# A change to a kernel

A Trainium2 kernel in raw Bass. Each change is traced through the code before it is run; then its result is given, and at the end why.

## The inputs

From the reference program:

~~~python
kernel_name = 'mk_decoder_postln_d1_seqx_r4_be45d5'
~~~

The reference program's inputs, by name, type and shape:

~~~text
x: float32 [16, 256, 256]
ctx_1024: float32 [16, 256, 256]
mask_BxS2_bk0: bool [16, 256]
L0_attn_W_in: float32 [2064, 256]
L0_attn_b_in: float32 [2064]
L0_attn_in_ln_w: float32 [256]
L0_attn_in_ln_b: float32 [256]
L0_attn_W_out: float32 [256, 512]
L0_attn_out_ln_w: float32 [256]
L0_attn_out_ln_b: float32 [256]
L0_attn_smear_factor: float32 [16]
L0_attn_log_scale: float32 [16]
L0_xattn_g1: float32 [256]
L0_xattn_b1: float32 [256]
L0_xattn_g2: float32 [256]
L0_xattn_b2: float32 [256]
L0_xattn_Wq: float32 [256, 1024]
L0_xattn_Wkv: float32 [256, 2048]
L0_xattn_Wout: float32 [1024, 256]
L0_ffn_Wr: float32 [256, 8]
L0_ffn_br: float32 [8]
L0_ffn_W1: float32 [8, 256, 1024]
L0_ffn_b1: float32 [8, 1024]
L0_ffn_W2: float32 [8, 1024, 256]
L0_ffn_b2: float32 [8, 256]
~~~

## The kernel

This version passes the check below. Parts that the changes do not touch are left out, as marked.

~~~python
from contextlib import ExitStack
import numpy as np
import concourse.bass as bass
from concourse import mybir
F32 = mybir.dt.float32
F32R = mybir.dt.float32r
U8 = mybir.dt.uint8
I32 = mybir.dt.int32
U32 = mybir.dt.uint32
ALU = mybir.AluOpType
ACT = mybir.ActivationFunctionType
AX_X = mybir.AxisListType.X
P = 128
B, S, D = 16, 256, 256
TC = S // P
KC = D // P
# ... lines 17 to 32 left out
E, F, TOP = 8, 1024, 2
T = B * S
FC = F // P
SLOTS = 256
N_TILES = (T * TOP + E * (SLOTS - 1)) // SLOTS
REGION = T
SPARE = E * REGION
JUNK = SPARE + (N_TILES + 1) * SLOTS
LIST = JUNK + E * REGION + S
SC = SLOTS // P
MAX_TILES = REGION // SLOTS
RING = 3
ROUNDS = N_TILES // RING
assert N_TILES % RING == 0
class Signal:
    def __init__(self, sem, per, start=None):
        self.sem, self.per = sem, per
        self.start = per if start is None else start
    def at(self, b, n):
        return b * self.per + (self.start + n)
def decoder_layer(nc, x, ctx_in, mask, w_in_t, w_out_t, wq, wkv, wout, cols, rows, heads_rows, y_bias, wr,
# ... lines 54 to 58 left out
    with stack:
        def sem(name):
            return stack.enter_context(nc.semaphore(name))
        def sig(name, per, start=None):
            return Signal(sem(name), per, start)
# ... lines 64 to 69 left out
        with ExitStack() as inner:
            def half(name, shape):
# ... lines 72 to 85 left out
def self_phase(nc, sem, sig, x, w_in_t, w_out_t, wq, wkv, wout, wr, cols, rows, heads_rows, y_bias, x1_dram, list_dram,
# ... lines 87 to 90 left out
    PROB_RING, PT_RING = 6, 4
    with ExitStack() as stack:
        def sb(name, shape, dt=F32):
            return stack.enter_context(nc.sbuf_tensor(name, shape, dt))
# ... lines 95 to 190 left out
        def _(sp):
            def rows_of(nb):
                return x[nb].rearrange("(c p) d -> p c d", p=P)
            def pass_wait(s, value):
                sp.wait_ge(s.sem, value)
                sp.sem_inc(passed["sp"], 1)
# ... lines 197 to 226 left out
            sp.dma_start(list_dram[0:JUNK, :].rearrange("(p n) a -> p (n a)", p=P), zero_list[:]).then_inc(list_zeroed, 16)
# ... lines 228 to 236 left out
            with sp.Fori(0, B) as b:
                pass_wait(zx_ready, zx_ready.at(b, 1))
                sp.dma_start(x_raw[:], rows_of((b + 2) % B)).then_inc(x_loaded.sem, 16)
                pass_wait(x_res_ready, x_res_ready.at(b, 1))
                sp.dma_start(x_again[:], rows_of(b)).then_inc(again_loaded.sem, 16)
                spread_early(b)
                pass_wait(x1_ready, x1_ready.at(b, 1))
# ... lines 244 to 251 left out
            for g in range(HPC):
                sp.wait_ge(parts_loaded[g].sem, parts_loaded[g].at(B - 1, parts_loaded[g].per))
        @block.gpsimd
        def _(pool):
# ... lines 256 to 278 left out
            def low_q(b):
                for n in range(2):
# ... lines 281 to 283 left out
                    pool.tensor_tensor(q_lo[:, m, :], q_t[:, m, :], q_hi[:, m, :].bitcast(F32), ALU.subtract).then_inc(q_split.sem, 1)
            def low_k(b):
                for n in range(2):
                    m = slice(2 * n, 2 * n + 2)
                    pool.wait_ge(k_hi_ready.sem, k_hi_ready.at(b, n + 1))
                    pool.tensor_tensor(k_lo[:, m, :], k_t[:, m, :], k_hi[:, m, :].bitcast(F32), ALU.subtract).then_inc(k_split.sem, 1)
# ... lines 290 to 313 left out
        def _(act):
# ... lines 315 to 322 left out
            for k in range(KC):
                nc.scalar.copy(win_hi[:, k, :], win_s[:, k, :]).then_inc(consts_a, 1)
# ... lines 325 to 329 left out
            def exps(b, u):
                act.wait_ge(score_taken.sem, score_taken.at(b, u + 1))
                slot = prob[:, u % PROB_RING, :]
# ... lines 333 to 336 left out
            def take_transposed(b, u):
                act.wait_ge(pt_filled.sem, pt_filled.at(b, u + 1))
                act.wait_ge(av_done.sem, av_done.at(b, u - PT_RING + 1))
                nc.scalar.copy(pt[:, u % PT_RING, :], ptb[u % 2][:, 0:3 * P]).then_inc(pt_taken[u % 2].sem, 1)
            def take_xt(b):
# ... lines 342 to 347 left out
                nc.scalar.copy(xn_hi[:], xn_t[:]).then_inc(xn_hi_ready.sem, 1)
            def take_y(b):
                filled(b, YP)
                taken(nc.scalar.activation(gate_tanh[:], proj[YP % 2][0:HEADS, 0:S], ACT.Tanh, bias=half_by[:, 0:1], scale=0.5), YP)
            def take_q(b, n):
                f = QP + n
                if n == 0:
                    act.wait_ge(q_split.sem, q_split.at(b - 1, 2))
                    for g in range(HPC):
                        act.wait_ge(parts_loaded[g].sem, parts_loaded[g].at(b - 1, parts_loaded[g].per))
# ... lines 358 to 372 left out
            def high_k(b, n):
                f = KP + n
                act.wait_ge(proj_taken[f % 2].sem, proj_taken[f % 2].at(b, f // 2 + 1))
                nc.scalar.copy(k_hi[:, 2 * n:2 * n + 2, :], k_t[:, 2 * n:2 * n + 2, :]).then_inc(k_hi_ready.sem, 1)
# ... lines 377 to 391 left out
                def part(b):
                    filled(b, WO + c)
                    act.wait_ge(out_used.sem, out_used.at(b - 1, 1))
                    taken(nc.scalar.copy(out_s[:, c, :], proj[(WO + c) % 2][:, 0:D]), WO + c)
# ... lines 396 to 406 left out
            for s in (exp_ready, *pt_taken):
                act.sem_inc(s.sem, s.per)
# ... lines 409 to 425 left out
        def _(dve):
# ... lines 427 to 450 left out
            for k in range(KC):
                dve.wait_ge(consts_a, 2 + k + 1)
                dve.tensor_tensor(win_lo[:, k, :], win_s[:, k, :], win_hi[:, k, :].bitcast(F32), ALU.subtract).then_inc(consts_v, 1)
# ... lines 454 to 456 left out
            for s in (residual_ready, x1_ready, x1_stored, out_used, score_taken, rden_ready, prob_ready):
                dve.sem_inc(s.sem, s.per)
# ... lines 459 to 476 left out
            def low_x(b):
                dve.wait_ge(xn_hi_ready.sem, xn_hi_ready.at(b, 1))
                dve.tensor_tensor(xn_lo[:], xn_t[:], xn_hi[:].bitcast(F32), ALU.subtract).then_inc(xn_split.sem, 1)
            def forget_gates(b):
# ... lines 481 to 485 left out
                for g in range(HPC):
                    dve.wait_ge(parts_loaded[g].sem, parts_loaded[g].at(b - 1, parts_loaded[g].per))
                dve.tensor_copy(pos_parts[0:HEADS, :], pos[:]).then_inc(pos_steps.sem, 1)
                dve.wait_ge(pos_steps.sem, pos_steps.at(b, 3))
                dve.tensor_tensor(pos_parts[32:32 + HEADS, :], pos[:], pos_parts[0:HEADS, :].bitcast(F32),
                                  ALU.subtract).then_inc(pos_steps.sem, 1)
# ... lines 492 to 523 left out
            def masked_scores(b, u):
                apart(pt_filled, pt_filled.at(b, u - PROB_RING + 1))
                apart(score_filled, score_filled.at(b, u + 1))
                slot, bank = prob[:, u % PROB_RING, :], score[u % 2]
# ... lines 528 to 534 left out
            def probabilities(b, u):
                dve.wait_ge(rden_ready.sem, rden_ready.at(b, u + 1))
                slot = prob[:, u % PROB_RING, :]
# ... lines 538 to 594 left out
        def _(pe):
# ... lines 596 to 643 left out
            def scores(b, u):
                g, m = divmod(u, EC)
                pe.wait_ge(score_taken.sem, score_taken.at(b, u - 1))
                if m == 0:
                    pe.wait_ge(parts_loaded[g].sem, parts_loaded[g].at(b - 1, parts_loaded[g].per))
# ... lines 649 to 672 left out
                def part(b):
                    pe.wait_ge(gated.sem, gated.at(b, 2))
                    bk_ = free(b, WO + c)
                    full(project(bk_[:, 0:D], lambda k: gated_t[:, k, c * P:(c + 1) * P], lambda k: wo[:, k, :], EC))
# ... lines 677 to 718 left out
def cross_phase(nc, sem, sig, ctx_in, mask, x1_dram, x2_dram, list_dram, ident, vx, pt, wq_s, wkv_s, wox, wr_s, col, row,
# ... lines 720 to 728 left out
    PROB_RING = 6
    QUADS = HEADS // 4
    with ExitStack() as stack:
        def sb(name, shape, dt=F32):
            return stack.enter_context(nc.sbuf_tensor("x_" + name, shape, dt))
        def bank(name):
            return stack.enter_context(nc.psum_tensor("x_" + name, [P, 512], F32))
        def signal(name, per, start=None):
# ... lines 737 to 739 left out
        before = sb("before", [P, P])
# ... lines 741 to 840 left out
        def _(sp):
            x1_rows, x2_rows = (a.rearrange("(b c p) d -> b p c d", c=TC, p=P) for a in (x1_dram, x2_dram))
            def pass_wait(s, value):
                sp.wait_ge(s.sem, value)
                sp.sem_inc(passed["sp"], 1)
# ... lines 846 to 855 left out
            with sp.Fori(0, B) as b:
                pass_wait(mask_ready, mask_ready.at(b - 1, 1))
                sp.dma_start(mask_raw[:], mask[(b + 1) % B].broadcast_to([P, S // 4])).then_inc(mask_loaded.sem, 16)
                pass_wait(zlat_ready, zlat_ready.at(b, 1))
                sp.dma_start(x1_raw[:], x1_rows[(b + 3) % (B + 1)]).then_inc(x1_loaded.sem, 16)
                pass_wait(zctx_ready, zctx_ready.at(b, 1))
                sp.dma_start(ctx_raw[:], context_of((b + 2) % B)).then_inc(ctx_loaded.sem, 16)
                pass_wait(x2_ready, x2_ready.at(b, 1))
# ... lines 864 to 872 left out
        def _(pool):
# ... lines 874 to 877 left out
            pool.iota(expert_i[:], pattern=[[1, E]], base=0, channel_multiplier=0).then_inc(consts, 1)
            pool.iota(token_i[:], pattern=[[P, TC]], base=-S, channel_multiplier=1).then_inc(consts, 1)
# ... lines 880 to 891 left out
            def low_keys(b):
                for n in range(2):
                    keys = slice(n * S, (n + 1) * S)
                    pool.wait_ge(keys_hi_ready.sem, keys_hi_ready.at(b, n + 1))
                    pool.tensor_tensor(keys_lo[:, :, keys], keys_t[n], keys_hi[:, :, keys].bitcast(F32),
                                       ALU.subtract).then_inc(keys_split.sem, 1)
# ... lines 898 to 901 left out
            def low_part(b, n):
                pool.wait_ge(high_ready.sem, high_ready.at(b, n + 1))
                lows_over(b, n)
                pool.tensor_tensor(part_of(n, q_lo, k_lo), whole_of(n), part_of(n, q_hi, k_hi).bitcast(F32),
                                   ALU.subtract).then_inc(low_ready.sem, 1)
            def scatter(b):
# ... lines 908 to 920 left out
                pool.wait_ge(scattered.sem, scattered.at(b, scattered.per))
                pool.sem_inc(scatter_over.sem, 1)
            for s in (scatter_over, token_steps):
                pool.sem_inc(s.sem, s.per)
# ... lines 925 to 948 left out
        def _(act):
# ... lines 950 to 953 left out
            def exps(b, u):
                act.wait_ge(score_taken.sem, score_taken.at(b, u + 1))
                slot = prob[:, u % PROB_RING, :]
                nc.scalar.activation(slot, slot, ACT.Exp, bias=low[:, u:u + 1], scale=-1.0,
                                     accum_out=den[:, u:u + 1]).then_inc(exp_ready.sem, 1)
            def take_transposed(b, u):
                act.wait_ge(pt_filled.sem, pt_filled.at(b, u + 1))
                act.wait_ge(av_done.sem, av_done.at(b, u // 4 - 1))
                nc.scalar.copy(pt[:, u % PX_RING, :], ptb[u % 2][:, :]).then_inc(pt_taken[u % 2].sem, 1)
            def take_values(b, m):
# ... lines 964 to 966 left out
                nc.scalar.copy(ox_t[:, m, :], av[m % 2][:, 0:S]).then_inc(av_taken[m % 2].sem, 1)
# ... lines 968 to 973 left out
            def take_keys_t(b, f, w, bias, n):
# ... lines 975 to 981 left out
                nc.scalar.copy(keys_hi[:, :, keys], keys_t[n]).then_inc(keys_hi_ready.sem, 1)
# ... lines 983 to 986 left out
            def high_part(b, n):
# ... lines 988 to 991 left out
                nc.scalar.copy(part_of(n, q_hi, k_hi), whole_of(n)).then_inc(high_ready.sem, 1)
# ... lines 993 to 997 left out
            def part(n):
                return lambda b: high_part(b, n)
            def v_part(fills, n, half):
                return lambda b: take_v(b, fills[n], n, half)
            for s in (exp_ready, margin_tanh_ready, *pt_taken, *av_taken):
                act.sem_inc(s.sem, s.per)
            act.wait_ge(consts, N_CONSTS)
            for hi, w in weights:
                nc.scalar.copy(hi, w).then_inc(weights_hi, 1)
# ... lines 1007 to 1034 left out
        def _(dve):
# ... lines 1036 to 1043 left out
            dve.memset(junk_off[:], float(JUNK)).then_inc(consts_v, 1)
# ... lines 1045 to 1047 left out
            dve.tensor_scalar(next_free[:], expert_no[:], float(REGION), float(JUNK), ALU.mult, ALU.add).then_inc(consts_v, 1)
# ... lines 1049 to 1051 left out
            for s in (residual_ready, x2_ready, x2_stored, score_taken, prob_ready, rden_ready, route_steps, margin_steps,
                      margin_ready, either_ready, slot_ready):
                dve.sem_inc(s.sem, s.per)
# ... lines 1055 to 1069 left out
            def input_normalised(b):
                for ln, n, z, raw, ready in ((LN_LAT, 1, zlat, x1_raw, zlat_ready), (LN_CTX, 0, zctx, ctx_raw, zctx_ready)):
                    dve.wait_ge(rstd_ready[ln].sem, rstd_ready[ln].at(b, NTH[ln]))
                    if not isinstance(b, int):
# ... lines 1074 to 1091 left out
            def take_part(b, n):
                f = KQ[n]
                if not (isinstance(b, int) and n < WHOLES):
# ... lines 1095 to 1097 left out
            def take_v(b, f, n, half):
                filled(b, f)
                last = (b, XC // 2) if half == 0 else (b - 1, XC)
                dve.wait_ge(av_done.sem, av_done.at(*last))
                taken(dve.tensor_copy(vx[:, n, 512 * half:512 * (half + 1)], proj[f % 2][:, :]), f)
            def spread_mask(b):
                dve.wait_ge(mask_loaded.sem, mask_loaded.at(b, 16))
                dve.wait_ge(score_taken.sem, score_taken.at(b, UNITS))
                dve.tensor_scalar(mask_add[:, 0:S], mask_raw[:].bitcast(U8), 1.0, -MASKED, ALU.subtract, ALU.mult).then_inc(mask_ready.sem, 1)
# ... lines 1107 to 1116 left out
            def probabilities(b, h):
                dve.wait_ge(rden_ready.sem, rden_ready.at(b, h + 1))
                for u in (2 * h, 2 * h + 1):
                    slot = prob[:, u % PROB_RING, :]
                    ins = dve.tensor_scalar(slot, slot, rden[:, u:u + 1], None, ALU.mult)
                ins.then_inc(prob_ready.sem, 1)
            def best_two(b):
# ... lines 1124 to 1147 left out
                dve.tensor_tensor(margin[:], best[:, :, 0], best[:, :, 1], ALU.subtract).then_inc(margin_ready.sem, 1)
                dve.tensor_tensor(either[:], chosen[:, :, 0, :], chosen[:, :, 1, :], ALU.add).then_inc(either_ready.sem, 1)
            def list_places(b):
# ... lines 1151 to 1162 left out
                dve.tensor_scalar(next_free[:], next_free[:], junk_off[:, 0:1], None, ALU.subtract)
# ... lines 1164 to 1170 left out
            def part(n):
                return lambda b: take_part(b, n)
            def v_part(fills, n, half):
                return lambda b: take_v(b, fills[n], n, half)
# ... lines 1175 to 1179 left out
            for n, ((hi, w), lo) in enumerate(zip(weights, weights_lo)):
                dve.wait_ge(weights_hi, n + 1)
                dve.tensor_tensor(lo, w, hi.bitcast(F32), ALU.subtract).then_inc(weights_split, 1)
# ... lines 1183 to 1191 left out
            with dve.Fori(0, B) as b:
# ... lines 1193 to 1206 left out
            dve.tensor_tensor(counts[:], next_free[:], expert_base[:], ALU.subtract).then_inc(counts_ready, 1)
        @block.tensor
        def _(pe):
# ... lines 1210 to 1251 left out
            def keys_of(b, f, n):
                if f == 0:
                    pe.wait_ge(keys_split.sem, keys_split.at(b, n + 1))
                chunk_pair(b, KQ[3 * f + n], (wkv_hi, wkv_lo), 2 * f * P, slice(n * S, (n + 1) * S))
            def queries(b, f):
                chunk_pair(b, KQ[3 * f + 2], (wq_hi, wq_lo), 2 * f * P, slice(S, N_KEYS))
            def values_of(b, fills, n, half):
                bk_ = free(b, fills[n])
                cols = slice(INNER + 512 * half, INNER + 512 * (half + 1))
# ... lines 1261 to 1284 left out
            def scores(b, i):
# ... lines 1286 to 1290 left out
                tokens = slice(c * P, (c + 1) * P)
                for a, z in ((0, 0), (1, 0), (0, 1)):
                    for o in range(2):
                        rows = slice(DH_X * o, DH_X * (o + 1))
# ... lines 1295 to 1325 left out
            def v_parts(fills, half):
                return [lambda b, n=n: values_of(b, fills, n, half) for n in range(NC)]
# ... lines 1328 to 1332 left out
            first, second = v_parts(V0, 0), v_parts(V1, 1)
# ... lines 1334 to 1337 left out
            for f in range(LT + 1, FILLS):
                if f in KQ:
                    kq[KQ.index(f)](-1)
                elif f in V0:
                    first[V0.index(f)](-1)
# ... lines 1343 to 1347 left out
            before_ = {1: second[1], 2: second[2], 4: last_values_and_context, 5: latents_transposed, 6: x2_transposed,
                       8: kq[1], 9: kq[2], 10: kq[3], 11: kq[4], 12: kq[6], 13: kq[7], 14: kq[8], 15: kq[9], 16: kq[10],
                       17: kq[11], 18: first[3]}
            after_ = {0: second[0], 1: output, 6: kq[0], 7: logits, 9: prefixes, 11: kq[5], 13: first[0], 15: first[1],
                      17: first[2]}
            scores(0, 0)
            with pe.Fori(0, B) as b:
# ... lines 1355 to 1370 left out
                    rest[f](B)
                else:
                    skip(B, f)
# ... lines 1374 to 1379 stand in the diff
        def bank(name):
            return stack.enter_context(nc.psum_tensor(name, [P, 512], F32))
        def sig(name, per, start=None):
            return Signal(sem(name), per, RING * per if start is None else start)
        tile_i = sb("tile_i", [P, N_TILES], I32)
        tile_no = sb("tile_no", [P, N_TILES])
# ... lines 1386 to 1391 left out
        is_past = sb("is_past", [P, N_TILES, E])
        past_tiles = sb("past_tiles", [P, N_TILES, E])
        expert_f = sb("expert_f", [P, N_TILES])
        first_f = sb("first_f", [P, N_TILES])
        expert_rows_f = sb("expert_rows_f", [P, N_TILES])
        tile_base = sb("tile_base", [P, N_TILES], I32)
        tile_expert = sb("tile_expert", [P, N_TILES], I32)
# ... lines 1399 to 1406 left out
        w1_half, w2_half = ([slice(n * size // HALVES, (n + 1) * size // HALVES) for n in range(HALVES)] for size in (KC, FC))
        w1_s = sb("w1_s", [P, KC, F])
        w2_s = sb("w2_s", [P, FC, D])
        w1_lo = [sb(f"w1_lo{i}", [P, KC, F], F32R) for i in range(RING)]
        w2_lo = [sb(f"w2_lo{i}", [P, FC, D], F32R) for i in range(RING)]
        b1_s = [sb(f"b1_s{i}", [P, FC]) for i in range(RING)]
        b2_s = [sb(f"b2_s{i}", [P, D]) for i in range(RING)]
        w1_hi = [sb(f"w1_hi{i}", [P, KC, F], F32R) for i in range(RING)]
        w2_hi = [sb(f"w2_hi{i}", [P, FC, D], F32R) for i in range(RING)]
        tokens = [sb(f"tokens{i}", [P, SC], I32) for i in range(RING)]
# ... lines 1417 to 1425 stand in the diff
        xb = [sb(f"xb{q}", [P, TC, D]) for q in range(2)]
        half_sum = sb("half_sum", [P, TC, D])
        res3 = sb("res3", [P, TC, D])
# ... lines 1429 to 1434 left out
        h_bank = [bank(f"h_bank{i}") for i in range(FC // 2)]
# ... lines 1436 to 1439 left out
        w1_loaded = [sig(f"w1_loaded{n}", 16, 0) for n in range(HALVES)]
        w2_loaded = [sig(f"w2_loaded{n}", 16, 0) for n in range(HALVES)]
        b1_loaded = [sig(f"b1_loaded{i}", 16, 0) for i in range(RING)]
        b2_loaded = [sig(f"b2_loaded{i}", 16, 0) for i in range(RING)]
        tokens_loaded = [sig(f"tokens_loaded{i}", 16, 0) for i in range(RING)]
        gathered = [sig(f"gathered{i}", 16 * SC, 0) for i in range(RING)]
        y_stored = [Signal(sem(f"y_stored{i}"), 16, 16) for i in range(RING)]
        xt_filled, xt_taken = sig("xt_filled", 1), sig("xt_taken", 1)
        h_filled, h_taken = sig("h_filled", FC // 2), sig("h_taken", FC // 2)
        y_filled, y_taken = sig("y_filled", 1), sig("y_taken", 1)
        xg_hi_ready, w1_hi_ready, w2_hi_ready = sig("xg_hi_ready", 1, 0), sig("w1_hi_ready", HALVES, 0), sig("w2_hi_ready", HALVES, 0)
        w1_split, w2_split = sig("w1_split", HALVES, 0), sig("w2_split", HALVES, 0)
        h_hi_ready, h_split = sig("h_hi_ready", FC // 2, 0), sig("h_split", FC // 2, 0)
# ... lines 1453 to 1455 left out
        out_stored = [Signal(sem(f"out_stored{q}"), 16, 16) for q in range(2)]
        sum_steps = Signal(sem("sum_steps"), 3, 6)
        stats3 = Signal(sem("stats3"), 1, 2)
# ... lines 1459 to 1464 stand in the diff
            def pass_wait(s, value):
# ... lines 1466 to 1514 stand in the diff
                if not isinstance(r, int):
                    pass_wait(sum_steps, sum_steps.at(b - 2, 2))
                sp.dma_start(xb[q][:], x2_rows[b + 1]).then_inc(xb_loaded[q].sem, 16)
            def store_out(r, q):
                b = 2 * r + q
                pass_wait(ob_ready, ob_ready.at(b, 1))
# ... lines 1521 to 1523 left out
            with sp.Fori(1, B // 2) as r:
# ... lines 1525 to 1532 left out
        def _(pool):
            pool.iota(tile_i[:], pattern=[[1, N_TILES]], base=0, channel_multiplier=0).then_inc(consts, 1)
            pool.iota(bound_i[:], pattern=[[SLOTS, MAX_TILES]], base=0, channel_multiplier=0).then_inc(consts, 1)
            pool.memset(half_e[:], -0.5).then_inc(consts, 1)
            pool.iota(region_i[:], pattern=[[REGION, E]], base=0, channel_multiplier=0).then_inc(consts, 1)
            pool.wait_ge(consts, 4)
            pool.tensor_copy(region[:], region_i[:]).then_inc(consts, 1)
            pool.tensor_copy(tile_no[:], tile_i[:]).then_inc(consts, 1)
# ... lines 1541 to 1573 stand in the diff
                b = 2 * r + q
                pool.wait_ge(slots_ready.sem, slots_ready.at(b, 1))
                pool.sem_inc(passed["pool"], 1)
                pool.wait_ge(sum_steps.sem, sum_steps.at(b - 2, 2))
                pool.sem_inc(passed["pool"], 1)
                for c in range(TC):
                    for j in range(TOP):
                        pool.indirect_dma_start(yb[q][:, c, j, :], None, y_dram, bass.IndirectOffsetOnAxis(
# ... lines 1582 to 1589 left out
            with pool.Fori(0, B // 2 - 1) as r:
# ... lines 1591 to 1594 left out
            rows(B // 2 - 1, 1)
            reciprocal_root(B - 2)
            reciprocal_root(B - 1)
# ... lines 1598 to 1643 stand in the diff
                dve.wait_ge(s.sem, value)
                dve.sem_inc(passed["dve"], 1)
            def step(ins, n):
# ... lines 1647 to 1654 left out
            step(dve.tensor_tensor(is_past[:], tile_no[:].unsqueeze(2).broadcast_to([P, N_TILES, E]),
                                   last_tile[:].unsqueeze(1).broadcast_to([P, N_TILES, E]), ALU.is_ge), 4)
            step(dve.tensor_tensor(past_tiles[:], is_past[:], tiles_of[:].unsqueeze(1).broadcast_to([P, N_TILES, E]),
# ... lines 1658 to 1661 left out
            step(dve.tensor_tensor(first_f[:], tile_no[:], first_f[:], ALU.subtract), 8)
            dve.tensor_scalar(tile_expert[:], expert_f[:], float(E - 1), None, ALU.min)
            step(dve.scalar_tensor_tensor(out=expert_rows_f[:], in0=first_f[:], scalar=float(SLOTS), in1=expert_rows_f[:],
                                          op0=ALU.mult, op1=ALU.add), 9)
            dve.tensor_copy(tile_base[:], expert_rows_f[:]).then_inc(plan, 1)
            own = slots[:, 1:B + 1, :, :].rearrange("p b c j -> p (b c j)")
            dve.memset(closing[:, 0:1], 0.0)
            dve.tensor_scalar(closing[:, 1:E], tiles_of[:, 0:E - 1], float(SLOTS), float(REGION), ALU.mult, ALU.subtract)
            step(dve.tensor_tensor(in_region[:], own.unsqueeze(2).broadcast_to([P, B * TC * TOP, E]),
                                   region[:].unsqueeze(1).broadcast_to([P, B * TC * TOP, E]), ALU.is_ge), 11)
            step(dve.tensor_tensor(gaps[:], in_region[:], closing[:].unsqueeze(1).broadcast_to([P, B * TC * TOP, E]),
                                   ALU.mult), 12)
            step(dve.tensor_reduce(gap[:], gaps[:], AX_X, ALU.add), 13)
# ... lines 1675 to 1731 stand in the diff
                                row_no[:, bass.ds(b, 1), :, :].rearrange("p o c j -> p (o c) j")).then_inc(slots_ready.sem, 1)
            def combine(r, q, last=False):
                b = 2 * r + q
                g = gates[:, b + 1, :, :] if isinstance(b, int) else gates[:, bass.ds(b + 1, 1), :, :].rearrange("p o c j -> p (o c) j")
                dve.wait_ge(xb_loaded[q].sem, xb_loaded[q].at(r, 16))
                dve.wait_ge(rows_back[q].sem, rows_back[q].at(r, rows_back[q].per))
# ... lines 1738 to 1758 left out
                for c in range(TC):
                    ins = dve.tensor_scalar(ob[q][:, c, :], res3[:, c, :], mv3[:, c, 0:1], rstd3[:, c:c + 1],
                                            ALU.subtract, ALU.mult)
# ... lines 1762 to 1764 left out
            with dve.Fori(0, B // 2 - 1) as r:
# ... lines 1766 to 1768 left out
                combine(B // 2 - 1, q, last=True)
        @block.tensor
        def _(pe):
# ... lines 1772 to 1780 stand in the diff
                        ins = transpose(xt_bank[:, k * SLOTS + c * P:k * SLOTS + (c + 1) * P],
# ... lines 1782 to 1789 stand in the diff
                for m in range(FC // 2):
                    pe.wait_ge(h_taken.sem, h_taken.at(t - 1, m + 1))
                    for n in range(2):
                        f = 2 * m + n
                        for k in range(KC):
                            for a, z in part_pairs:
# ... lines 1796 to 1804 stand in the diff
                    for f in range(FC):
                        if c == 0 and f % 2 == 0:
                            pe.wait_ge(h_split.sem, h_split.at(t, f // 2 + 1))
                        for a, z in part_pairs:
# ... lines 1809 to 1825 stand in the diff
    def a(name):
        return np.asarray(inputs[name])
    def by_partition(v):
# ... lines 1829 to 1832 left out
    arrays = {
# ... lines 1834 to 1851 left out
        "b1": a("L0_ffn_b1").reshape(E, FC, P).transpose(0, 2, 1),
# ... lines 1853 to 1862 left out
~~~

## The check

Each version is built for the chip and then run in the instruction-level simulator with its race detector on. The run must end, and the outputs must be finite and agree with the reference within bounds. A version can fail by a data race, a semaphore race, a deadlock, NaN or inf, wrong values, a read of memory that it has not written, or a refusal by the build. The simulator fills memory that was never written with NaN and refuses most reads of bytes that still belong to an earlier tile.

## Change 1, to the kernel above

~~~diff
--- before.py
+++ after.py
@@ -1374,6 +1374,9 @@
 def expert_phase(nc, sem, w1, b1, w2, b2, x2_dram, list_dram, out, ident, gates, slots, counts):
     y_dram = nc.dram_tensor("expert_rows", (N_TILES * SLOTS, D), F32).ap()
     HALVES = 2
+    H_RING = 2
+    AHEAD = 4
+    PAIR_ROUNDS = (N_TILES - AHEAD) // (RING * H_RING)
     with ExitStack() as stack:
         def sb(name, shape, dt=F32):
             return stack.enter_context(nc.sbuf_tensor(name, shape, dt))
@@ -1417,9 +1420,9 @@
         xg = [sb(f"xg{i}", [P, SC, D]) for i in range(RING)]
         xg_hi = [sb(f"xg_hi{i}", [P, KC, SLOTS], F32R) for i in range(RING)]
         xg_lo = [sb(f"xg_lo{i}", [P, KC, SLOTS], F32R) for i in range(RING)]
-        h_lo = sb("h_lo", [P, FC, SLOTS], F32R)
-        h_t = sb("h_t", [P, FC, SLOTS])
-        h_hi = sb("h_hi", [P, FC, SLOTS], F32R)
+        h_t = [sb(f"h_t{q}", [P, 2, SLOTS]) for q in range(2)]
+        h_hi = [sb(f"h_hi{q}", [P, FC, SLOTS], F32R) for q in range(H_RING)]
+        h_lo = [sb(f"h_lo{q}", [P, FC, SLOTS], F32R) for q in range(H_RING)]
         y_s = [sb(f"y_s{i}", [P, SC, D]) for i in range(RING)]
         own_slots = [sb(f"own_slots{q}", [P, TC, TOP], I32) for q in range(2)]
         yb = [sb(f"yb{q}", [P, TC, TOP, D]) for q in range(2)]
@@ -1459,6 +1462,21 @@
         var3_ready, rstd3_ready = Signal(sem("var3_ready"), 1, 2), Signal(sem("rstd3_ready"), 1, 2)
         ob_ready = Signal(sem("ob_ready"), 1, 2)
         N_PLAN = 10
+        class Tile:
+            def __init__(self, r, n):
+                self.r, self.n = r, n
+                self.t, self.turn = r * (RING * H_RING) + n, r * H_RING + n // RING
+                self.slot, self.half = n % RING, n % H_RING
+            def ahead(self, k):
+                return Tile(self.r, self.n + k)
+            def exists(self):
+                return not isinstance(self.t, int) or 0 <= self.t < N_TILES
+        def tiles_of_rounds(eng, first, body):
+            with eng.Fori(first, PAIR_ROUNDS) as r:
+                for n in range(RING * H_RING):
+                    body(Tile(r, n))
+            for n in range(PAIR_ROUNDS * RING * H_RING, N_TILES):
+                body(Tile(0, n))
         block = stack.enter_context(nc.Block())
         @block.sync
         def _(sp):
@@ -1466,49 +1484,64 @@
                 if not (isinstance(value, int) and value <= 0):
                     sp.wait_ge(s.sem, value)
                     sp.sem_inc(passed["sp"], 1)
-            def load_tokens(r, i):
-                base = sp.value_load(tile_base[0:1, bass.ds(r * RING + i, 1)], min_val=0, max_val=JUNK - SLOTS)
-                pass_wait(gathered[i], gathered[i].at(r, 0))
+            def load_tokens(tile):
+                t, i = tile.t, tile.slot
+                base = sp.value_load(tile_base[0:1, bass.ds(t, 1)], min_val=0, max_val=JUNK - SLOTS)
+                pass_wait(gathered[i], gathered[i].at(tile.turn - 1, gathered[i].per))
                 sp.dma_start(tokens[i][:], list_dram[bass.ds(base, SLOTS), :].rearrange("(p c) a -> p (c a)", p=P)).then_inc(tokens_loaded[i].sem, 16)
-            def load_w1(r, i):
-                t = r * RING + i
+            def load_w1(tile):
+                t, i = tile.t, tile.slot
                 e = sp.value_load(tile_expert[0:1, bass.ds(t, 1)], min_val=0, max_val=E - 1)
                 for n, part in enumerate(w1_half):
                     pass_wait(w1_split, w1_split.at(t - 1, n + 1))
                     sp.dma_start(w1_s[:, part, :], w1[e].rearrange("(k p) f -> p k f", p=P)[:, part, :]).then_inc(w1_loaded[n].sem, 16)
+            def load_b1(tile):
+                t, i = tile.t, tile.slot
+                e = sp.value_load(tile_expert[0:1, bass.ds(t, 1)], min_val=0, max_val=E - 1)
+                pass_wait(h_taken, h_taken.at(t - RING, FC // 2))
                 sp.dma_start(b1_s[i][:], b1[e]).then_inc(b1_loaded[i].sem, 16)
-            def load_w2(r, i):
-                t = r * RING + i
+            def load_w2(tile):
+                t, i = tile.t, tile.slot
                 e = sp.value_load(tile_expert[0:1, bass.ds(t, 1)], min_val=0, max_val=E - 1)
                 for n, part in enumerate(w2_half):
                     pass_wait(w2_split, w2_split.at(t - 1, n + 1))
                     sp.dma_start(w2_s[:, part, :], w2[e].rearrange("(k p) d -> p k d", p=P)[:, part, :]).then_inc(w2_loaded[n].sem, 16)
+            def load_b2(tile):
+                t, i = tile.t, tile.slot
+                e = sp.value_load(tile_expert[0:1, bass.ds(t, 1)], min_val=0, max_val=E - 1)
                 pass_wait(y_taken, y_taken.at(t - RING, 1))
                 sp.dma_start(b2_s[i][:], b2[e].broadcast_to([P, D])).then_inc(b2_loaded[i].sem, 16)
-            def load(r, i):
-                if not (isinstance(r, int) and r * RING + i == N_TILES - 1):
-                    load_tokens(r + (i + 1) // RING, (i + 1) % RING)
-                    load_w1(r + (i + 1) // RING, (i + 1) % RING)
-                load_w2(r, i)
-            def store(r, i):
-                t = r * RING + i
+            def store(tile):
+                t, i = tile.t, tile.slot
                 pass_wait(y_taken, y_taken.at(t, 1))
                 sp.dma_start(y_dram.rearrange("(t p c) d -> t p c d", p=P, c=SC)[t], y_s[i][:]).then_inc(y_stored[i].sem, 16)
+            def period(tile):
+                if tile.ahead(4).exists():
+                    load_tokens(tile.ahead(4))
+                if tile.ahead(-1).exists():
+                    store(tile.ahead(-1))
+                if tile.ahead(2).exists():
+                    load_b2(tile.ahead(2))
+                if tile.ahead(3).exists():
+                    load_b1(tile.ahead(3))
+                if tile.ahead(4).exists():
+                    load_w1(tile.ahead(4))
+                if tile.ahead(3).exists():
+                    load_w2(tile.ahead(3))
             sp.wait_ge(plan, N_PLAN)
-            load_tokens(0, 0)
-            load_w1(0, 0)
-            for i in range(RING):
-                load(0, i)
-            store(0, 0)
-            def load_and_store(r):
-                for i in range(RING):
-                    load(r, i)
-                    store(r - 1 + (i + 1) // RING, (i + 1) % RING)
-            with sp.Fori(1, ROUNDS - 1) as r:
-                load_and_store(r)
-            load_and_store(ROUNDS - 1)
-            for i in range(1, RING):
-                store(ROUNDS - 1, i)
+            for n in range(RING):
+                load_tokens(Tile(0, n))
+                load_w1(Tile(0, n))
+                load_b1(Tile(0, n))
+                load_w2(Tile(0, n))
+                if n < 2:
+                    load_b2(Tile(0, n))
+            load_tokens(Tile(0, RING))
+            load_w1(Tile(0, RING))
+            for n in range(RING * H_RING):
+                period(Tile(0, n))
+            tiles_of_rounds(sp, 1, period)
+            store(Tile(0, N_TILES - 1))
             x2_rows, out_rows = (a.rearrange("(b c p) d -> b p c d", c=TC, p=P) for a in (x2_dram, out))
             def load_x2(r, q):
                 b = 2 * r + q
@@ -1541,33 +1574,34 @@
             pool.tensor_copy(bound[:], bound_i[:]).then_inc(consts, 1)
             pool.sem_inc(var3_ready.sem, var3_ready.start)
             pool.sem_inc(rstd3_ready.sem, rstd3_ready.start)
-            def gather(r, i):
-                t = r * RING + i
-                pool.wait_ge(tokens_loaded[i].sem, tokens_loaded[i].at(r, 16))
+            def gather(tile):
+                t, i = tile.t, tile.slot
+                pool.wait_ge(tokens_loaded[i].sem, tokens_loaded[i].at(tile.turn, 16))
                 pool.sem_inc(passed["pool"], 1)
                 pool.wait_ge(xt_filled.sem, xt_filled.at(t - RING, 1))
                 pool.sem_inc(passed["pool"], 1)
                 for c in range(SC):
                     pool.indirect_dma_start(xg[i][:, c, :], None, x2_dram, bass.IndirectOffsetOnAxis(
                         ap=tokens[i][:, c:c + 1].bitcast(U32), axis=0)).then_inc(gathered[i].sem, 16)
-            def low_w2(r, i):
-                t = r * RING + i
-                for n, part in enumerate(w2_half):
-                    pool.wait_ge(w2_hi_ready.sem, w2_hi_ready.at(t, n + 1))
-                    pool.tensor_tensor(w2_lo[i][:, part, :], w2_s[:, part, :], w2_hi[i][:, part, :].bitcast(F32),
-                                       ALU.subtract).then_inc(w2_split.sem, 1)
-            def ahead(part, r, i, n):
-                part(r + (i + n) // RING, (i + n) % RING)
-            gather(0, 0)
-            gather(0, 1)
-            low_w2(0, 0)
-            with pool.Fori(0, ROUNDS - 1) as r:
-                for i in range(RING):
-                    ahead(gather, r, i, 2)
-                    ahead(low_w2, r, i, 1)
-            gather(ROUNDS - 1, 2)
-            low_w2(ROUNDS - 1, 1)
-            low_w2(ROUNDS - 1, 2)
+            def low_w2(tile, n):
+                t, i = tile.t, tile.slot
+                pool.wait_ge(w2_hi_ready.sem, w2_hi_ready.at(t, n + 1))
+                pool.tensor_tensor(w2_lo[i][:, w2_half[n], :], w2_s[:, w2_half[n], :], w2_hi[i][:, w2_half[n], :].bitcast(F32),
+                                  ALU.subtract).then_inc(w2_split.sem, 1)
+            def period(tile):
+                if tile.ahead(RING).exists():
+                    gather(tile.ahead(RING))
+                if tile.ahead(2).exists():
+                    for n in range(HALVES):
+                        low_w2(tile.ahead(2), n)
+            for n in range(RING):
+                gather(Tile(0, n))
+            for tile in (Tile(0, 0), Tile(0, 1)):
+                for n in range(HALVES):
+                    low_w2(tile, n)
+            for n in range(RING * H_RING):
+                period(Tile(0, n))
+            tiles_of_rounds(pool, 1, period)
             for i in range(RING):
                 pool.wait_ge(y_stored[i].sem, y_stored[i].at(ROUNDS, 0))
             def rows(r, q):
@@ -1598,46 +1632,48 @@
         @block.scalar
         def _(act):
             act.sem_inc(h_taken.sem, h_taken.start)
-            def gelus(r, i):
-                t = r * RING + i
-                act.wait_ge(b1_loaded[i].sem, b1_loaded[i].at(r, 16))
-                act.wait_ge(y_filled.sem, y_filled.at(t - 1, 1))
+            def gelus(tile):
+                t, i, q = tile.t, tile.slot, tile.half
+                act.wait_ge(b1_loaded[i].sem, b1_loaded[i].at(tile.turn, 16))
+                act.wait_ge(y_filled.sem, y_filled.at(t - H_RING, 1))
                 for m in range(FC // 2):
+                    if not (isinstance(t, int) and 4 * t + m < 2):
+                        act.wait_ge(h_split.sem, h_split.at(t, m - 1))
                     act.wait_ge(h_filled.sem, h_filled.at(t, m + 1))
                     for n in range(2):
                         f = 2 * m + n
-                        ins = nc.scalar.activation(h_t[:, f, :], h_bank[m][:, n * SLOTS:(n + 1) * SLOTS], ACT.Gelu,
+                        ins = nc.scalar.activation(h_t[m % 2][:, n, :], h_bank[m][:, n * SLOTS:(n + 1) * SLOTS], ACT.Gelu,
                                                    bias=b1_s[i][:, f:f + 1])
                     ins.then_inc(h_taken.sem, 1)
                     act.wait_ge(h_taken.sem, h_taken.at(t, m + 1))
-                    nc.scalar.copy(h_hi[:, 2 * m:2 * m + 2, :], h_t[:, 2 * m:2 * m + 2, :]).then_inc(h_hi_ready.sem, 1)
-            def high_rows(r, i):
-                t = r * RING + i
+                    nc.scalar.copy(h_hi[q][:, 2 * m:2 * m + 2, :], h_t[m % 2][:]).then_inc(h_hi_ready.sem, 1)
+            def high_rows(tile):
+                t, i = tile.t, tile.slot
                 act.wait_ge(xt_filled.sem, xt_filled.at(t, 1))
                 act.wait_ge(h_filled.sem, h_filled.at(t - RING, FC // 2))
                 nc.scalar.copy(xg_hi[i][:].rearrange("p k s -> p (k s)"), xt_bank[:, :]).then_inc(xg_hi_ready.sem, 1)
-            def high_w1(r, i):
-                t = r * RING + i
+            def high_w1(tile):
+                t, i = tile.t, tile.slot
                 act.wait_ge(h_filled.sem, h_filled.at(t - RING, FC // 2))
                 for n, part in enumerate(w1_half):
                     act.wait_ge(w1_loaded[n].sem, w1_loaded[n].at(t, 16))
                     nc.scalar.copy(w1_hi[i][:, part, :], w1_s[:, part, :]).then_inc(w1_hi_ready.sem, 1)
-            def ahead(part, r, i, n):
-                part(r + (i + n) // RING, (i + n) % RING)
-            high_rows(0, 0)
-            high_w1(0, 0)
-            high_w1(0, 1)
-            with act.Fori(0, ROUNDS - 1) as r:
-                for i in range(RING):
-                    gelus(r, i)
-                    ahead(high_rows, r, i, 1)
-                    ahead(high_w1, r, i, 2)
-            gelus(ROUNDS - 1, 0)
-            high_rows(ROUNDS - 1, 1)
-            high_w1(ROUNDS - 1, 2)
-            gelus(ROUNDS - 1, 1)
-            high_rows(ROUNDS - 1, 2)
-            gelus(ROUNDS - 1, 2)
+            def period(tile):
+                if tile.ahead(3).exists():
+                    high_w1(tile.ahead(3))
+                if tile.ahead(1).exists():
+                    gelus(tile.ahead(1))
+                if tile.ahead(2).exists():
+                    high_rows(tile.ahead(2))
+            high_w1(Tile(0, 0))
+            high_rows(Tile(0, 0))
+            high_w1(Tile(0, 1))
+            gelus(Tile(0, 0))
+            high_rows(Tile(0, 1))
+            high_w1(Tile(0, 2))
+            for n in range(RING * H_RING):
+                period(Tile(0, n))
+            tiles_of_rounds(act, 1, period)
         @block.vector
         def _(dve):
             def apart(s, value):
@@ -1675,57 +1711,63 @@
             step(dve.tensor_tensor(row_no[:].rearrange("p b c j -> p (b c j)"), own, gap[:], ALU.add), 14)
             for s in (xt_taken, y_taken, slots_ready, sum_steps, stats3, ob_ready, *y_stored, *out_stored):
                 dve.sem_inc(s.sem, s.start)
-            def low_rows(r, i):
-                t = r * RING + i
+            def low_rows(tile):
+                t, i = tile.t, tile.slot
                 dve.wait_ge(xg_hi_ready.sem, xg_hi_ready.at(t, 1))
                 dve.tensor_tensor(xg_lo[i][:].rearrange("p k s -> p (k s)"), xt_bank[:, :],
                                   xg_hi[i][:].bitcast(F32).rearrange("p k s -> p (k s)"), ALU.subtract).then_inc(xt_taken.sem, 1)
-            def high_w2(r, i):
-                t = r * RING + i
+            def high_w2(tile, n):
+                t, i = tile.t, tile.slot
                 dve.wait_ge(y_filled.sem, y_filled.at(t - RING, 1))
-                for n, part in enumerate(w2_half):
-                    dve.wait_ge(w2_loaded[n].sem, w2_loaded[n].at(t, 16))
-                    dve.tensor_copy(w2_hi[i][:, part, :], w2_s[:, part, :]).then_inc(w2_hi_ready.sem, 1)
-            def low_w1(r, i):
-                t = r * RING + i
+                dve.wait_ge(w2_loaded[n].sem, w2_loaded[n].at(t, 16))
+                dve.tensor_copy(w2_hi[i][:, w2_half[n], :], w2_s[:, w2_half[n], :]).then_inc(w2_hi_ready.sem, 1)
+            def low_w1(tile):
+                t, i = tile.t, tile.slot
                 for n, part in enumerate(w1_half):
                     dve.wait_ge(w1_hi_ready.sem, w1_hi_ready.at(t, n + 1))
                     dve.tensor_tensor(w1_lo[i][:, part, :], w1_s[:, part, :], w1_hi[i][:, part, :].bitcast(F32),
                                       ALU.subtract).then_inc(w1_split.sem, 1)
-            def low_hidden(r, i):
-                t = r * RING + i
-                for m in range(FC // 2):
-                    f = slice(2 * m, 2 * m + 2)
-                    dve.wait_ge(h_hi_ready.sem, h_hi_ready.at(t, m + 1))
-                    dve.tensor_tensor(h_lo[:, f, :], h_t[:, f, :], h_hi[:, f, :].bitcast(F32), ALU.subtract).then_inc(h_split.sem, 1)
-            def take_y(r, i):
-                t = r * RING + i
-                dve.wait_ge(b2_loaded[i].sem, b2_loaded[i].at(r, 16))
-                dve.wait_ge(y_stored[i].sem, y_stored[i].at(r, 0))
+            def low_hidden(tile, m):
+                t, q = tile.t, tile.half
+                f = slice(2 * m, 2 * m + 2)
+                dve.wait_ge(h_hi_ready.sem, h_hi_ready.at(t, m + 1))
+                dve.tensor_tensor(h_lo[q][:, f, :], h_t[m % 2][:], h_hi[q][:, f, :].bitcast(F32), ALU.subtract).then_inc(h_split.sem, 1)
+            def take_y(tile):
+                t, i = tile.t, tile.slot
+                dve.wait_ge(b2_loaded[i].sem, b2_loaded[i].at(tile.turn, 16))
+                dve.wait_ge(y_stored[i].sem, y_stored[i].at(tile.turn, 0))
                 dve.wait_ge(y_filled.sem, y_filled.at(t, 1))
                 dve.tensor_tensor(y_s[i][:], y_bank[i][:, :].rearrange("p (c d) -> p c d", c=SC),
                                   b2_s[i][:].unsqueeze(1).broadcast_to([P, SC, D]), ALU.add).then_inc(y_taken.sem, 1)
-            def ahead(part, r, i, n):
-                part(r + (i + n) // RING, (i + n) % RING)
-            low_w1(0, 0)
-            low_rows(0, 0)
-            high_w2(0, 0)
-            low_w1(0, 1)
-            with dve.Fori(0, ROUNDS - 1) as r:
-                for i in range(RING):
-                    low_hidden(r, i)
-                    ahead(low_rows, r, i, 1)
-                    ahead(high_w2, r, i, 1)
-                    ahead(low_w1, r, i, 2)
-                    take_y(r, i)
-            for i in range(RING):
-                low_hidden(ROUNDS - 1, i)
-                if i + 1 < RING:
-                    low_rows(ROUNDS - 1, i + 1)
-                    high_w2(ROUNDS - 1, i + 1)
-                if i + 2 < RING:
-                    low_w1(ROUNDS - 1, i + 2)
-                take_y(ROUNDS - 1, i)
+            def period(tile):
+                if tile.ahead(-1).exists():
+                    take_y(tile.ahead(-1))
+                if tile.ahead(3).exists():
+                    low_w1(tile.ahead(3))
+                for m in range(FC // 2):
+                    if tile.ahead(2).exists():
+                        if m % 2 == 0:
+                            high_w2(tile.ahead(2), m // 2)
+                    if tile.ahead(1).exists():
+                        low_hidden(tile.ahead(1), m)
+                if tile.ahead(2).exists():
+                    low_rows(tile.ahead(2))
+            low_w1(Tile(0, 0))
+            low_rows(Tile(0, 0))
+            low_w1(Tile(0, 1))
+            for m in range(FC // 2):
+                if m % 2 == 0:
+                    high_w2(Tile(0, 0), m // 2)
+                low_hidden(Tile(0, 0), m)
+            low_rows(Tile(0, 1))
+            low_w1(Tile(0, 2))
+            for m in range(FC // 2):
+                if m % 2 == 0:
+                    high_w2(Tile(0, 1), m // 2)
+            for n in range(RING * H_RING):
+                period(Tile(0, n))
+            tiles_of_rounds(dve, 1, period)
+            take_y(Tile(0, N_TILES - 1))
             def places(r, q):
                 b = 2 * r + q
                 dve.tensor_copy(own_slots[q][:], row_no[:, b, :, :] if isinstance(b, int) else
@@ -1772,9 +1814,9 @@
             for s in (xt_filled, h_filled, y_filled):
                 pe.sem_inc(s.sem, s.start)
             matmul, transpose = nc.tensor.matmul, nc.tensor.transpose
-            def rows_transposed(r, i):
-                t = r * RING + i
-                pe.wait_ge(gathered[i].sem, gathered[i].at(r, gathered[i].per))
+            def rows_transposed(tile):
+                t, i = tile.t, tile.slot
+                pe.wait_ge(gathered[i].sem, gathered[i].at(tile.turn, gathered[i].per))
                 pe.wait_ge(xt_taken.sem, xt_taken.at(t - 1, 1))
                 for k in range(KC):
                     for c in range(SC):
@@ -1782,8 +1824,8 @@
                                         xg[i][:, c, k * P:(k + 1) * P], ident[:])
                 ins.then_inc(xt_filled.sem, 1)
             part_pairs = ((0, 0), (0, 1), (1, 0))
-            def first_product(r, i):
-                t = r * RING + i
+            def first_product(tile):
+                t, i = tile.t, tile.slot
                 w, xs = (w1_hi[i], w1_lo[i]), (xg_hi[i], xg_lo[i])
                 pe.wait_ge(w1_split.sem, w1_split.at(t, HALVES))
                 pe.wait_ge(xt_taken.sem, xt_taken.at(t, 1))
@@ -1796,9 +1838,9 @@
                                 ins = matmul(h_bank[m][:, n * SLOTS:(n + 1) * SLOTS], w[a][:, k, f * P:(f + 1) * P],
                                              xs[z][:, k, :], start=(k == 0 and a + z == 0), stop=(k == KC - 1 and a == 1))
                     ins.then_inc(h_filled.sem, 1)
-            def second_product(r, i):
-                t = r * RING + i
-                h, w = (h_hi, h_lo), (w2_hi[i], w2_lo[i])
+            def second_product(tile):
+                t, i, q = tile.t, tile.slot, tile.half
+                h, w = (h_hi[q], h_lo[q]), (w2_hi[i], w2_lo[i])
                 pe.wait_ge(w2_split.sem, w2_split.at(t, HALVES))
                 pe.wait_ge(y_taken.sem, y_taken.at(t - RING, 1))
                 for c in range(SC):
@@ -1809,17 +1851,16 @@
                             ins = matmul(y_bank[i][:, c * D:(c + 1) * D], h[a][:, f, c * P:(c + 1) * P], w[z][:, f, :],
                                          start=(f == 0 and a + z == 0), stop=(f == FC - 1 and a == 1))
                 ins.then_inc(y_filled.sem, 1)
-            rows_transposed(0, 0)
-            with pe.Fori(0, ROUNDS - 1) as r:
-                for i in range(RING):
-                    first_product(r, i)
-                    rows_transposed(r + (i + 1) // RING, (i + 1) % RING)
-                    second_product(r, i)
-            for i in range(RING):
-                first_product(ROUNDS - 1, i)
-                if i + 1 < RING:
-                    rows_transposed(ROUNDS - 1, i + 1)
-                second_product(ROUNDS - 1, i)
+            def period(tile):
+                if tile.ahead(1).exists():
+                    first_product(tile.ahead(1))
+                if tile.ahead(2).exists():
+                    rows_transposed(tile.ahead(2))
+                second_product(tile)
+            rows_transposed(Tile(0, 0))
+            first_product(Tile(0, 0))
+            rows_transposed(Tile(0, 1))
+            tiles_of_rounds(pe, 0, period)
 def kernel(**inputs):
     from concourse import bacc
     from concourse.bass_utils import run_bass_kernel_spmd
~~~

### Trace

1. The diff, hunk by hunk.
- Constants: `H_RING = 2`, `AHEAD = 4`, `PAIR_ROUNDS`.
- Buffers: `h_t` becomes two [P, 2, SLOTS] tiles; `h_hi` and `h_lo` become two [P, FC, SLOTS] tiles each.
- `Tile` and `tiles_of_rounds` replace the (r, i) indexing.
- SP: loads of tokens, w1, b1, w2, b2 and the store are reordered; `tokens_loaded`, `gathered`, `w1_split`, `w2_split`, `h_taken`, `y_taken` are touched.
- Pool: `gather` now runs three tiles ahead; `low_w2` is split by half.
- ACT: `gelus` waits on `h_split` and on `y_filled` of t - 2; the order of `high_w1`, `high_rows` and `gelus` changes.
- DVE: `high_w2` and `low_hidden` are interleaved per m; `take_y` moves to the start of the next period.
- PE: `first_product` of t + 1 goes before `second_product` of t.

2. Constants. T = 16 * 256 = 4096, so N_TILES = (8192 + 8 * 255) // 256 = 10232 // 256 = 39. ROUNDS = 13 and the assertion holds. PAIR_ROUNDS = 35 // 6 = 5, so loops cover tiles to 29 and the tail covers 30 to 38. The furthest index in a loop is r = 4, n = 5, plus 4: tile 33, below 39. In the tail `exists()` compares integers, so nothing past 38 is touched.

3. `Tile` arithmetic. For r = 1, n = 0, `ahead(-1)` gives t = 5, turn = 2 + (-1 // 3) = 1, slot = -1 % 3 = 2, half 1. Tile 5 is turn 1, slot 2, half 1, which agrees. For n = 5 plus 4, turn = 2r + 3 and t = 6r + 9, which also agrees.

4. Space. Growth is 36 KiB against 24 KiB, 12 KiB more. Visible expert buffers in bytes: w1_s and w2_s 16384; four weight rings 98304; b1 and b2 3168; xg, xg_hi, xg_lo 18432; h 36864; y_s 6144; yb 8192; xb 4096; half_sum and res3 4096; own_slots and tokens 56; plan tiles 3588. That is 199324. Some declarations are left out (`ob`, `in_region`, `gaps` among them); at their used shapes these three add about 8192, giving 207516 against about 208 KiB = 212992. The complete total cannot be formed from the printed lines, but they show no overflow.

5. `h_t` reuse. Does the two-deep `h_t` get overwritten early? Unit u = 4t + m writes `h_t[m % 2]`, last read by unit u - 2. `act.wait_ge(h_split.sem, h_split.at(t, m - 1))` asks for 4t + m - 1 splits, so units 0 to u - 2 are finished. For t = 1, m = 0 this is 3, covering unit 2. The guard skips units 0 and 1 only. The earlier ACT copy's read is also covered, since the split waits on `h_hi_ready`.

6. `h_hi`/`h_lo` reuse. Tile t takes the half of tile t - 2. `y_filled.at(t - H_RING, 1)` waits for that tile's second product; for t = 0 it is -2 + 3 + 1 = 2, met by the start of 3. The DVE write to `h_lo` follows through `h_hi_ready`.

7. Start-up on SP. The prologue runs `load_tokens`, `load_w1`, `load_b1`, `load_w2`, then `load_b2` for n < 2.
- n = 0: `gathered[0].at(-1, 32)` = 0, skipped. `w1_split.at(-1, 1)` and `.at(-1, 2)` are -1 and 0, skipped. `h_taken.at(-3, 4)` = -12 + 12 + 4 = 4, met by the start of 12. `w2_split` at -1 is skipped. `y_taken.at(-3, 1)` = 1, met by the start.
- n = 1: tokens 1 issue; `load_w1` waits for `w1_split` 1 and 2; `h_taken` 8 is met; `load_w2` waits for `w2_split.at(0, 1)` = 1 and then `.at(0, 2)` = 2.
- n = 2: only after those waits does SP reach `load_tokens(Tile(0, 2))`.

8. Is `w1_split` 2 reachable? ACT's `high_w1(Tile(0, 0))` needs `w1_loaded` 16, issued in n = 0, and DVE's `low_w1(Tile(0, 0))` follows. Yes; SP proceeds to the `w2_split` wait.

9. Who raises `w2_split`? It starts at 0, is absent from the printed lists of start increments, and its printed increment is `ALU.subtract).then_inc(w2_split.sem, 1)` in Pool's `low_w2`. Pool's order is:
`for n in range(RING): gather(Tile(0, n))`, then `for tile in (Tile(0, 0), Tile(0, 1)):` with `low_w2(tile, n)`.
So all three gathers stand ahead of `low_w2` of tile 0 in Pool's stream.

10. Can Pool pass the third gather? `gather(Tile(0, 2))` runs `pool.wait_ge(tokens_loaded[i].sem, tokens_loaded[i].at(tile.turn, 16))` with i = 2, turn 0: value 0 * 16 + 0 + 16 = 16 on `tokens_loaded[2]`. That semaphore starts at 0 and is raised by SP's `load_tokens` for slot 2. Its first issue is in prologue trip n = 2, behind SP's `w2_split` wait of trip n = 1.

11. The cycle therefore closes: SP waits for `w2_split` >= 1 before it loads tokens 2; Pool waits for `tokens_loaded[2]` >= 16 before it computes `low_w2` of tile 0. Could either wait be skipped? `pass_wait` skips only integers at or below 0, and the value is 1. `pool.wait_ge` has no guard. Each engine follows its own instruction stream, so neither can step over its wait. No data or timing changes this.

12. Do the others break it? DVE runs `high_w2(Tile(0, 0), 0)` and raises `w2_hi_ready`, but only Pool turns that into `w2_split`. PE does `rows_transposed(0)`, `first_product(0)` and `rows_transposed(1)` from gathers 0 and 1, and `first_product(1)` once w1 of tile 1 is split; `second_product(0)` stops at `w2_split` 2. ACT's `high_w1(Tile(0, 2))` needs w1 of tile 2, also behind SP's wait. DVE stops at `low_w1(Tile(0, 2))`. None feeds `tokens_loaded[2]`.

13. Against the removed order: Pool gathered tiles 0 and 1 and then ran `low_w2(0, 0)`, while SP loaded tokens 1 and w1 of tile 1 before w2 of tile 0. No third token load lay behind a w2 split there. The added third gather makes the cycle.

14. Remaining places. `load_b2(t + 2)` waits for `y_taken` of t - 1, the slot's former tile. `load_b1(t + 3)` waits for `h_taken` of t. Gather t + 3 waits for `xt_filled` of t. These reuse waits match their slots.

15. Weighing. The index arithmetic and the h rings hold. The SP/Pool cycle at start-up is met on every schedule, before the first second product. A space refusal is a lesser possibility through undisclosed buffers. The forecast is a deadlock, with SP stuck at w2 of tile 1 and Pool at the gather of tile 2.

Verdict before the run: it deadlocks (chance of passing: 3 in 100).

### Result

The version deadlocked.

~~~text
DeadlockException: Deadlock detected!
simulate(): machine quiescent with 9 timeline(s) still parked — deadlock:
  Core 0: SP waits for PL, PL waits for SP.
  The program has branches, so an instruction said to be still to come may never run.
  Core 0: SP is stuck at I-4483 (EventSemaphore, just before kernel.py:1508): w2_split (Sem238) is 0 and must be >= 1. PL I-6610 (TensorTensor, kernel.py:1589) would add 1, but comes 6 instructions after I-6600, where PL is stuck; 41 more instructions would add to it.
  Core 0: PL is stuck at I-6600 (EventSemaphore, just before kernel.py:1584): tokens_loaded2 (Sem221) is 0 and must be >= 16. SP I-4523 (DMACopy, kernel.py:1491) would add 16, but comes 16 instructions after I-4483, where SP is stuck; 6 more instructions would add to it.
  Core 0: ACT is stuck at I-7111 (TensorCopy, kernel.py:1660): w1_loaded0 (Sem209) is 32 and must be >= 48. SP I-4539 (DMACopy, kernel.py:1497) would add 16, but comes 22 instructions after I-4483, where SP is stuck; 18 more instructions would add to it.
  Core 0: PE is stuck at I-9013 (EventSemaphore, just before kernel.py:1823): gathered2 (Sem224) is 0 and must be >= 32. PL I-6605 (DMACopy, kernel.py:1584) would add 16, but comes 3 instructions after I-6600, where PL is stuck; 13 more instructions would add to it.
  Core 0: DVE is stuck at 
~~~

## Trying a fix

Steps 9 to 11 found this: SP's `w2_split` (0, needs 1) and PL's `tokens_loaded2` (0, needs 16) are its cycle; ACT's and PE's lines follow, DVE's is cut. All three first token loads must precede SP's w2 waits, which keeps the gather three tiles ahead.

~~~diff
--- before.py
+++ after.py
@@ -1532,4 +1532,5 @@
             for n in range(RING):
                 load_tokens(Tile(0, n))
+            for n in range(RING):
                 load_w1(Tile(0, n))
                 load_b1(Tile(0, n))
~~~

The first three token loads skip their `gathered` wait, since its value is the integer 0, so Pool can pass all three gathers and reach `low_w2` of tile 0. `load_tokens(Tile(0, RING))` stays behind w2 of tile 2, but Pool's prologue supplies splits 3 and 4 before it gathers tile 3. Buffers and counts do not change. The remaining risk is a race or wrong value later in the new pipeline, which the early stop hid; the printed reuse waits match. Chance of passing: 87 in 100.

The patched version passed the check.

The patched version passed under this check (not run on a chip), so the wait cycle is gone and no race or wrong value followed it. The patch cures the fault and keeps the three-tile gather; it gives up only SP's interleaved start-up, as tokens 1 and 2 now issue before w1 of tile 0. "must precede" holds only for Pool's order as written: by the code, `gather(Tile(0, 2))` after `low_w2` of tile 0 would also do.

## Why change 1 failed

The deciding rule comes from the code and the message: two in-order streams each wait for an increment placed later in the other.

The old kernel was protected because Pool gathered only tiles 0 and 1 before `low_w2(0, 0)`, and SP loaded tokens 2 before w2 of tile 1; either order alone keeps this cycle from closing.

A chip would hang too (not run): the Trainium skill lists unsatisfiable semaphore waits as a cause of hangs.

The trace in hindsight. The verdict before the run was right; steps 9 to 11 decided it.

Step 12 is false in one place: "`second_product(0)` stops at `w2_split` 2". PE's `period(Tile(0, 0))` calls `rows_transposed(tile.ahead(2))` before `second_product(tile)`, so PE stops earlier, at its wait on `gathered[2]`. This does not touch the cycle.

Step 13's last sentence, "The added third gather makes the cycle", is false as it stands: under SP's old order the third gather alone would not close it. SP's new order, with w2 of tile 1 ahead of tokens 2, is needed too.

The ACT stop in step 12 is confirmed by the message. The stop it gives for DVE is likely, not shown. Step 4's doubt about space is settled: the program was built and ran, and the patched version, with the same buffers, passed.

To carry over. When start-up work on two engines is reordered for deeper prefetch, write both in-order streams side by side and check that no wait stands ahead of an increment on which its own supply depends, directly or through other engines. Here that meant Pool's third gather against SP's second `load_w2`.
